# A change to a kernel

A Trainium2 kernel in raw Bass. Each change is traced through the code before it is run; then its result is given, and at the end why.

## The inputs

From the reference program:

~~~python
kernel_name = 'mk_conv_preact_d2_conv_nchw64_8ecc4f'
_drawn_inputs = setup_inputs
def setup_inputs(seed: int = 0):
    np.random.seed(seed)
    _w = jnp.asarray
    def _rec_inputs():
        import jax
        import jax.numpy as jnp
        _gk = jax.random.key(seed)
        x = -0.000125 + 0.9999 * jax.random.normal(jax.random.fold_in(_gk, 1), (8, 64, 256, 256), jnp.float32)
        return x
    x = _rec_inputs()
    def _L0_conv_setup():
        import jax, jax.numpy as jnp
        import numpy as np
        from jax import lax
        KERNEL = 3
        STRIDE = 1
        PADDING = 1
        DILATION = 1
        key = jax.random.key(seed)
        k1, k2, k3, k4, k5 = jax.random.split(key, 5)
        B, C, H, W = (8, 64, 256, 256)
        x = jax.random.normal(k1, (B, C, H, W), dtype=jnp.float32)
        depthwise_weights = jax.random.normal(k2, (C, 1, KERNEL, KERNEL), dtype=jnp.float32)
        pointwise_weights = jax.random.normal(k3, (C, C, 1, 1), dtype=jnp.float32)
        attention_weights = jax.random.normal(k4, (C, C), dtype=jnp.float32)
        global_attention_weight = jax.random.normal(k5, (C, C), dtype=jnp.float32)
        return {'x': x, 'depthwise_weights': depthwise_weights, 'pointwise_weights': pointwise_weights, 'attention_weights': attention_weights, 'global_attention_weight': global_attention_weight}
    _L0_conv_all = _L0_conv_setup()
    _L0_conv_in = {k: v for k, v in _L0_conv_all.items() if k in ('depthwise_weights', 'pointwise_weights', 'attention_weights', 'global_attention_weight', )}
    del _L0_conv_all
    def _L1_conv_setup():
        import jax, jax.numpy as jnp
        import numpy as np
        from jax import lax
        B, CIN, COUT, K, H, W = (32, 64, 64, 3, 160, 160)
        STRIDE, PAD = (1, 1)
        key = jax.random.key(seed)
        kx, kw = jax.random.split(key)
        x = jax.random.normal(kx, (B, CIN, H, W), dtype=jnp.float32)
        fan_in, fan_out = (CIN * K * K, COUT * K * K)
        std = float(np.sqrt(2.0 / (fan_in + fan_out)))
        w = jax.random.normal(kw, (COUT, CIN, K, K), dtype=jnp.float32) * std
        return {'x': x, 'w': w}
    _L1_conv_all = _L1_conv_setup()
    _L1_conv_in = {k: v for k, v in _L1_conv_all.items() if k in ('w', )}
    del _L1_conv_all
    return {
        "x": x,
        "L0_conv_depthwise_weights": _L0_conv_in["depthwise_weights"],
        "L0_conv_pointwise_weights": _L0_conv_in["pointwise_weights"],
        "L0_conv_attention_weights": _L0_conv_in["attention_weights"],
        "L0_conv_global_attention_weight": _L0_conv_in["global_attention_weight"],
        "L1_conv_w": _L1_conv_in["w"],
    }
def setup_inputs(seed=0):
    import zlib
    import numpy as np
    out = dict(_drawn_inputs(seed))
    spreads = {}
    factors = {}
    for name, (base, spread) in spreads.items():
        noise = np.random.default_rng([zlib.crc32(name.encode()), seed]).standard_normal(out[name].shape)
        drawn = base * np.exp(spread * noise) if base else spread * noise
        out[name] = jnp.asarray(drawn.astype(out[name].dtype))
    for name, factor in factors.items():
        out[name] = (out[name] * factor).astype(out[name].dtype)
    return out
~~~

## The kernel

This version passes the check below. Parts that the changes do not touch are left out, as marked.

~~~python
from contextlib import ExitStack
import concourse.bass as bass
import numpy as np
from concourse import mybir
F32 = mybir.dt.float32
F16 = mybir.dt.float16
I16 = mybir.dt.int16
I32 = mybir.dt.int32
ALU = mybir.AluOpType
ACT = mybir.ActivationFunctionType
AX = mybir.AxisListType
RMAX = bass.bass_isa.ReduceOp.max
ds = bass.ds
C = 64
G = 4
HOME = 5
RSTAT = 4
LEAD = 6
SLOTS = 16
PIECES = 16
EPS = 1e-5
PACK = 1536.0
MAGIC = 12582912.0
XSCALE = 64.0
WEXP = 2.0 ** 14
class Chunk:
    def __init__(self, v, off):
        self.i = 4 * v + off
        self.par = off % 2
        self.q = off % 4
        self.half = 2 * v + off // 2
    def at(self, *numbers):
        return isinstance(self.i, int) and self.i in numbers
def conv_preact(nc, x, att, gatt, pwT, dw, w1T, w1n, ident, same_group, members, out):
    NB, _, H, W = x.shape
    NP = H // 2
    NC = NP // G
    NH = NC // 2
    NS = NC - RSTAT
    HW = W // 2
    PW = W + 2
    HPW = HW + 2
    CE = G * W
    NPIECE = NC // PIECES if NC % PIECES == 0 else 1
    NPIECES = NC // NPIECE
    assert NC == 32 and HOME > RSTAT and RSTAT % 2 == 0
    xv = x.rearrange("b c (s r) w -> b r c s w", r=2)
    ov = out.rearrange("b c (s r) w -> b r c s w", r=2)
    x4 = x.rearrange("b c (q s) w -> b c q (s w)", s=G)
    def place(par, i):
        if isinstance(i, int) and i < HOME:
            return (par * HOME + i) * CE
        return (i + HOME) * CE
    def taken(par, ch):
        at = place(par, ch.i)
        if ch.at(0):
            return [(at, 0, G + 1)]
        if ch.at(HOME - 1):
            return [(at + W, 1, G - 1), (place(par, HOME), G, 1)]
        if ch.at(NC - 1):
            return [(at + W, 1, G - 1)]
        return [(at + W, 1, G)]
    def kept(ch):
        if ch.at(0):
            return [(SLOTS - 1, 0, 1), (0, 1, G)]
        return [(G * ch.q, 1, G - 1 if ch.at(NC - 1) else G)]
    def buf(ch, j):
        return G * ch.par + j
    HEAD = [(0, None), (1, 0), (None, 1), (None, 2), (2, 3), (None, 4), (None, 5), (3, 6), (None, 7), (4, 8),
            (None, 9), (5, 10), (None, 11), (6, 12), (7, 13), (8, 14), (9, 15)]
    LOOP = (4, 7)
    LAST = [(u - LEAD, u) for u in range(4 * LOOP[1], NC)] + [(a, None) for a in range(NC - LEAD, NC)]
    with ExitStack() as ctx:
        def sb(name, shape, dt):
            return ctx.enter_context(nc.sbuf_tensor(name, shape, dt))
        def sem(name):
            return ctx.enter_context(nc.semaphore(name))
        psA = ctx.enter_context(nc.psum_tensor("psA", [128, 2, CE], F32))
        psB = ctx.enter_context(nc.psum_tensor("psB", [128, 2, CE // 2], F32))
        psS = ctx.enter_context(nc.psum_tensor("psS", [128, 512], F32))
# ... lines 81 to 83 left out
        xn = sb("xn", [128, 2 * G + 1, W], F16)
        xh = sb("xh", [128, SLOTS, PW], F16)
        xl = sb("xl", [128, SLOTS, PW], F16)
        sg = sb("sg", [128, 2 * G + 1, PW], F16)
        pk = sb("pk", [128, SLOTS, HPW], F16)
        rnd = sb("rnd", [128, 2, G, HW], F32)
        suma = sb("suma", [128, G, HW], F32)
        W0 = sb("W0", [128, 2, 3, 4, C], F16)
        W1 = sb("W1", [128, 3, 3, C], F16)
        bnt = sb("bnt", [128, 2 * NC, 6], F32)
        acc = sb("acc", [128, NC], F32)
# ... lines 95 to 107 left out
        MT = nflat[:, 3 * C:4 * C]
        U2, soft = (nflat[0:C, k * C:(k + 2) * C].rearrange("p (a c) -> p a c", a=2) for k in (4, 6))
        w1t = pk[:].rearrange("p s w -> p (s w)")[:, 0:2 * 9 * C].bitcast(F32).rearrange("p (t c) -> p t c", t=9)
        w1s = suma[:].rearrange("p g w -> p (g w)").bitcast(F16)[:, 0:9 * C].rearrange("p (t c) -> p t c", t=9)
        magic = sb("magic", [128, 1], F32)
# ... lines 113 to 119 left out
        mean0 = sb("mean0", [128, 1], F32)
        rstd0 = sb("rstd0", [128, 1], F32)
        mean1 = sb("mean1", [128, 1], F32)
        nmean1 = sb("nmean1", [128, 1], F32)
        osc = sb("osc", [128, 1], F32)
        wmean = sb("wmean", [128, 1], F32)
        w_in = sem("w_in")
        piece_in = [sem(f"piece_in{p}") for p in range(NPIECES)]
        ld = [sem("ring_load_even"), sem("ring_load_odd")]
        lds = [sem("stats_load_even"), sem("stats_load_odd")]
        stored = [sem("store_even"), sem("store_odd")]
        chain = sem("vector_chain")
        stats_chain = sem("stats_chain")
        mean_chain = sem("mean_chain")
        pz = sem("pool_zeroed")
        exps = sem("exps")
        w1sign = sem("w1sign")
        prep_mm = sem("weight_matmuls")
        mt_rdy = sem("mt_ready")
        w0_blocks = sem("w0_blocks")
        abs_rdy = sem("abs_ready")
        amax_rdy = sem("amax_ready")
        scale_rdy = sem("scale_ready")
        w0_rdy = sem("w0_ready")
        amax_all = sem("amax_all")
        w_rdy = sem("weights_ready")
        gt_rdy = sem("gt_ready")
        u_rdy = sem("u_ready")
        bn_done = sem("bn_done")
        bnr_done = sem("bn_of_ring_done")
        xc_rdy = sem("xc_ready")
        xn_rdy = sem("xhigh_plain_ready")
        xh_rdy = sem("xhigh_ready")
        xl_rdy = sem("xlow_ready")
        a_mm = sem("a_products")
        a_post = sem("a_added")
        bank_left = sem("bank_left")
        bank_turns = sem("bank_turns")
        sum_rdy = sem("sum_ready")
        avg_rdy = sem("avg_ready")
        mean1_rdy = sem("mean1_ready")
        sg_rdy = sem("signs_ready")
        pk_rdy = sem("packed_ready")
        b_mm = sem("b_products")
        rnd_rdy = sem("rounded_ready")
        suma_rdy = sem("suma_ready")
        y_rdy = sem("y_ready")
        aggr_rdy = sem("aggr_ready")
        gath_rdy = sem("stats_gathered")
        var_rdy = sem("var_ready")
        sqrt_rdy = sem("sqrt_ready")
        LO, HI = (0, C), (C, 128)
        block = ctx.enter_context(nc.Block())
        @block.sync
        def _(sp):
            def load_chunk(img, ch, freed=None):
                n = (img - 1) * NH + ch.half
                if not (isinstance(n, int) and n < 1):
                    sp.wait_ge(ld[ch.par], 32 * n)
                if freed is not None:
                    sp.wait_ge(stored[ch.par], 32 * freed)
                at = place(img % 2, ch.i)
                for r in range(2):
                    sp.dma_start(ring[64 * r:64 * r + 64, ds(at, CE)],
                                 xv[img, r, :, ds(ch.i * G, G), :]).then_inc(ld[ch.par], 16)
            def load_stats(img, ch):
                n = (img - 1) * NS + ch.i - RSTAT
                if not (isinstance(n, int) and n < 2):
                    sp.wait_ge(bn_done, n - 1)
                for r in range(2):
                    sp.dma_start(stats_x[64 * r:64 * r + 64, ch.par, :],
                                 x4[img, :, ds(2 * ch.i + r, 1), :]).then_inc(lds[ch.par], 16)
            def store_chunk(img, ch):
                sp.wait_ge(y_rdy, img * NC + ch.i + 1)
                n = img * NH + ch.half
                if not ch.at(0, 1):
                    sp.wait_ge(stored[ch.par], 32 * n)
                at = place(img % 2, ch.i)
                for r in range(2):
                    sp.dma_start(ov[img, r, :, ds(ch.i * G, G), :],
                                 ring[64 * r:64 * r + 64, ds(at, CE)]).then_inc(stored[ch.par], 16)
            def wait_stored(img, ch):
                sp.wait_ge(stored[ch.par], 32 * (img * NH + ch.half + 1))
            def load_piece(p):
                for r in range(2):
                    lo, hi = p * NPIECE, (p + 1) * NPIECE
                    for a, b in ((lo, min(hi, HOME)), (max(lo, HOME), hi)):
                        if a < b:
                            sp.dma_start(ring[64 * r:64 * r + 64, ds(place(0, a), (b - a) * CE)],
                                         xv[0, r, :, a * G:b * G, :]).then_inc(piece_in[p], 16)
            weights = ((attx[:, 0, :], att), (attx[:, 1, :], gatt), (pwt, pwT), (idt, ident),
                       (grp[:], same_group), (member[:], members), (dwt[0:C], dw), (dwt[C:128], dw),
                       (w1t[0:C], w1T), (w1t[C:128], w1T), (w1m[0:C, :], w1n), (w1m[C:128, :], w1n))
            for k, (dst, src) in enumerate(weights):
                sp.dma_start(dst, src).then_inc(w_in, 16)
                if k % 4 == 3:
                    load_piece(k // 4)
            for p in range(len(weights) // 4, NPIECES):
                load_piece(p)
            for i in range(HOME):
# ... lines 220 to 225 left out
            def turn(b, u, stats):
                if u.back2 is not None:
                    load_chunk(b + 1, u.back2, b * NH + u.back2.half + 1)
                if stats and u.ahead is not None:
                    load_stats(b + 2, u.ahead)
                if u.back1 is not None:
                    store_chunk(b, u.back1)
            class Around:
                def __init__(self, v, u):
                    static = isinstance(v, int)
                    self.back1 = Chunk(v, u - 1) if not static or u >= 1 else None
                    self.back2 = Chunk(v, u - 2) if not static or u - 2 >= HOME else None
                    self.ahead = Chunk(v, u - 6) if not static or u - 6 >= RSTAT + 2 else None
            def image(b, stats):
                if stats:
# ... lines 241 to 261 left out
            with sp.Fori(0, NB - 2) as b:
                image(b, True)
            image(NB - 2, False)
            for i in range(8):
                store_chunk(NB - 1, Chunk(0, i))
# ... lines 267 to 272 left out
        def _(pool):
            for edge in (0, PW - 1):
                nc.gpsimd.memset(xh[:, :, edge:edge + 1], 0.0).then_inc(pz, 1)
                nc.gpsimd.memset(xl[:, :, edge:edge + 1], 0.0).then_inc(pz, 1)
                nc.gpsimd.memset(sg[:, :, edge:edge + 1], 0.0).then_inc(pz, 1)
            nc.gpsimd.memset(magic[:], MAGIC).then_inc(pz, 1)
            pool.wait_ge(amax_rdy, 1)
            nc.gpsimd.partition_all_reduce(wst[:, 1:2], wst[:, 0:1], 128, RMAX).then_inc(amax_all, 1)
            pool.wait_ge(w0_rdy, 2)
            nc.gpsimd.tensor_tensor(W0[:, 1], W0t, W0[:, 0], ALU.subtract).then_inc(w_rdy, 1)
            def low_part(img, ch):
                n = img * NC + ch.i
                pool.wait_ge(xn_rdy, n + 1)
                for slot, j, rows in kept(ch):
                    k = buf(ch, j)
                    ins = nc.gpsimd.tensor_tensor(xl[:, slot:slot + rows, 1:W + 1], xc[:, k:k + rows],
                                                  xn[:, k:k + rows], ALU.subtract)
                ins.then_inc(xl_rdy, 1)
            def image(img):
                for i in range(4):
                    low_part(img, Chunk(0, i))
                with pool.Fori(1, NC // 4 - 1) as v:
                    for q in range(4):
                        low_part(img, Chunk(v, q))
                for i in range(NC - 4, NC):
                    low_part(img, Chunk(0, i))
# ... lines 299 to 302 left out
        def _(act):
# ... lines 304 to 317 left out
            for (p0, p1), rows in ((LO, (2, 1, 1, 0)), (HI, (1, 0, 2, 1))):
                for k, dy in enumerate(rows):
                    for dx in range(3):
                        ins = nc.scalar.activation(W0f[p0:p1, dx, k, :], MT[p0:p1, :], ACT.Copy,
                                                   scale=dwt[p0:p1, 3 * dy + dx:3 * dy + dx + 1])
            ins.then_inc(w0_blocks, 1)
            act.wait_ge(w0_blocks, 1)
            nc.scalar.activation(W0t, W0f, ACT.Abs).then_inc(abs_rdy, 1)
            act.wait_ge(scale_rdy, 1)
            nc.scalar.activation(W0t, W0f, ACT.Copy, scale=wst[:, 5:6]).then_inc(w0_rdy, 1)
            nc.scalar.activation(W0[:, 0], W0f, ACT.Copy, scale=wst[:, 5:6]).then_inc(w0_rdy, 1)
            act.wait_ge(pz, 7)
            def high_part(img, ch):
                n = img * NC + ch.i
                act.wait_ge(xc_rdy, n + 1)
                if not (isinstance(n, int) and n < 3):
                    act.wait_ge(a_mm, n - 2)
                k0 = buf(ch, 0 if ch.at(0) else 1)
                k1 = buf(ch, G if ch.at(NC - 1) else G + 1)
                nc.scalar.activation(xn[:, k0:k1], xc[:, k0:k1], ACT.Copy).then_inc(xn_rdy, 1)
                for (i0, i1), (o0, o1) in ((LO, HI), (HI, LO)):
                    for slot, j, rows in kept(ch):
                        k = buf(ch, j)
                        ins = nc.scalar.activation(xh[o0:o1, slot:slot + rows, 1:W + 1], xc[i0:i1, k:k + rows],
                                                   ACT.Copy)
                ins.then_inc(xh_rdy, 1)
            def signs(img, ch):
                n = img * NC + ch.i
                if ch.at(0):
                    act.wait_ge(mean1_rdy, img + 1)
                elif not ch.at(1):
                    act.wait_ge(pk_rdy, n - 1)
                for at, j, rows in taken(img % 2, ch):
                    k = buf(ch, j)
                    ins = nc.scalar.activation(sg[:, k:k + rows, 1:W + 1], ring[:, ds(at, rows * W)], ACT.Sign,
                                               bias=nmean1[:, 0:1])
                ins.then_inc(sg_rdy, 1)
            def round_b(img, ch):
                n = img * NC + ch.i
                act.wait_ge(b_mm, n + 1)
                if not ch.at(0, 1):
                    act.wait_ge(y_rdy, n - 1)
                nc.scalar.activation(rnd[:, ch.par], psB[:, ch.par], ACT.Identity, bias=magic[:, 0:1],
                                     scale=1.0 / PACK).then_inc(rnd_rdy, 1)
            def square_root(img):
                act.wait_ge(var_rdy, img + 1)
                nc.scalar.activation(st[:, 6:7], st[:, 5:6], ACT.Sqrt).then_inc(sqrt_rdy, 1)
# ... lines 365 to 374 left out
            def steps(b, order):
                for (a, u), (a1, u1) in zip(order, order[1:]):
                    if a1 is not None and a1 > 1:
                        high_part(b + 1, Chunk(0, a1))
                    if u1 is not None and u1 > 0:
                        signs(b, Chunk(0, u1))
                    if u is not None:
                        round_b(b, Chunk(0, u))
            def image(b, stats):
# ... lines 384 to 395 left out
            with act.Fori(0, NB - 2) as b:
                image(b, True)
            image(NB - 2, False)
            last = NB - 1
            signs(last, Chunk(0, 0))
            for u in range(4):
                signs(last, Chunk(0, u + 1))
                round_b(last, Chunk(0, u))
            with act.Fori(1, NC // 4 - 1) as v:
                for q in range(4):
                    signs(last, Chunk(v, q + 1))
                    round_b(last, Chunk(v, q))
            for u in range(NC - 4, NC):
                if u < NC - 1:
                    signs(last, Chunk(0, u + 1))
                round_b(last, Chunk(0, u))
        @block.tensor
        def _(pe):
            pe.wait_ge(gt_rdy, 1)
            pe.matmul(psS[0:C, 0:C], soft[:, 1, :], idt, start=True, stop=True)
            pe.matmul(psB[0:C, 0, 0:C], pwt, soft[:, 0, :], start=True, stop=True).then_inc(prep_mm, 1)
            pe.wait_ge(u_rdy, 1)
            pe.matmul(psB[:, 1, 0:C], U2.rearrange("p a c -> p (a c)"), GT, start=True,
                      stop=True).then_inc(prep_mm, 1)
            def mean_average(count):
                pe.wait_ge(sum_rdy, count)
                pe.matmul(psS[:, 0:1], grp[:], st[:, 0:1], start=True, stop=True).then_inc(avg_rdy, 1)
            def gather_stats(img):
                pe.wait_ge(aggr_rdy, img + 1)
                pe.matmul(psS[:, 0:8], grp[:], aggr4[:].rearrange("p a k -> p (a k)"), start=True,
                          stop=True).then_inc(gath_rdy, 1)
            def columns(ch, first, pairs, width):
                slot = (G * ch.q + first - 1) % SLOTS
                cut = min(pairs, SLOTS - slot)
                out = [(slot, cut, 0, cut * width)]
                if cut < pairs:
                    out.append((0, pairs - cut, cut * width, pairs * width))
                return out
            def layer0_whole(img, ch, between=None):
                n = img * NC + ch.i
                pe.wait_ge(xh_rdy, n + 1)
                if not (isinstance(n, int) and n < 2):
                    pe.wait_ge(a_post, n - 1)
                for g in range(G // 2):
                    for part in range(2):
                        for dx in range(3):
                            for k, (slot, rows, c0, c1) in enumerate(columns(ch, 2 * g, 2, W)):
                                pe.matmul(psA[:, ch.par, 2 * W * g + c0:2 * W * g + c1],
                                          W0[:, part, dx, 0:2, :].rearrange("p k m -> p (k m)"),
                                          xh[:, slot:slot + rows, dx:dx + W],
                                          start=(part + dx + k == 0), stop=False)
                if between is not None:
                    between()
                pe.wait_ge(xl_rdy, n + 1)
                for g in range(G // 2):
                    for dx in range(3):
                        for slot, rows, c0, c1 in columns(ch, 2 * g, 2, W):
                            pe.matmul(psA[:, ch.par, 2 * W * g + c0:2 * W * g + c1],
                                      W0[:, 0, dx, 2:4, :].rearrange("p k m -> p (k m)"),
                                      xl[:, slot:slot + rows, dx:dx + W], start=False, stop=False)
            def layer1_whole(img, ch):
                n = img * NC + ch.i
                pe.wait_ge(pk_rdy, n + 1)
                if not ch.at(0, 1):
                    pe.wait_ge(suma_rdy, n - 1)
                for dx in range(3):
                    for k, (slot, rows, c0, c1) in enumerate(columns(ch, 0, G, HW)):
                        pe.matmul(psB[:, ch.par, c0:c1], W1[:, dx, 0:2, :].rearrange("p k m -> p (k m)"),
                                  pk[:, slot:slot + rows, dx:dx + HW], start=(dx + k == 0), stop=False)
            def high_quarters(ch, g, part, dx, stop):
                above = columns(ch, 2 * g - 1, 2, W)
                if ch.at(0) and g == 0:
                    above = [(SLOTS - 1, 1, W, 2 * W)]
                for k, (slot, rows, c0, c1) in enumerate(above):
                    pe.matmul(psA[0:C, ch.par, 2 * W * g + c0:2 * W * g + c1], W0[0:C, part, dx, 3, :],
                              xh[0:C, slot:slot + rows, dx:dx + W], start=False, stop=stop and k + 1 == len(above))
                below = columns(ch, 2 * g + 1, 2, W)
                if ch.at(NC - 1) and g == 1:
                    below = [(below[0][0], 1, 0, W)]
                for k, (slot, rows, c0, c1) in enumerate(below):
                    mm = pe.matmul(psA[C:128, ch.par, 2 * W * g + c0:2 * W * g + c1], W0[C:128, part, dx, 2, :],
                                   xh[C:128, slot:slot + rows, dx:dx + W], start=False, stop=stop and k + 1 == len(below))
                return mm
            def low_quarters(ch, g, dx, stop):
                above = columns(ch, 2 * g - 1, 2, W)
                if ch.at(0) and g == 0:
                    above = [(SLOTS - 1, 1, W, 2 * W)]
                for k, (slot, rows, c0, c1) in enumerate(above):
                    pe.matmul(psA[0:C, ch.par, 2 * W * g + c0:2 * W * g + c1], W0[C:128, 0, dx, 1, :],
                              xl[C:128, slot:slot + rows, dx:dx + W], start=False, stop=stop and k + 1 == len(above))
                below = columns(ch, 2 * g + 1, 2, W)
                if ch.at(NC - 1) and g == 1:
                    below = [(below[0][0], 1, 0, W)]
                for k, (slot, rows, c0, c1) in enumerate(below):
                    mm = pe.matmul(psA[C:128, ch.par, 2 * W * g + c0:2 * W * g + c1], W0[0:C, 0, dx, 0, :],
                                   xl[0:C, slot:slot + rows, dx:dx + W], start=False, stop=stop and k + 1 == len(below))
                return mm
            def sign_quarters(ch, dx):
                above = columns(ch, -1, G, HW)
                if ch.at(0):
                    above = [(SLOTS - 1, 1, HW, 2 * HW), (0, 2, 2 * HW, G * HW)]
                for k, (slot, rows, c0, c1) in enumerate(above):
                    pe.matmul(psB[0:C, ch.par, c0:c1], W1[C:128, dx, 2, :], pk[C:128, slot:slot + rows, dx:dx + HW],
                              start=False, stop=(dx == 2 and k + 1 == len(above)))
                below = columns(ch, 1, G, HW)
                if ch.at(NC - 1):
                    below = [(below[0][0], G - 1, 0, (G - 1) * HW)]
                for k, (slot, rows, c0, c1) in enumerate(below):
                    mm = pe.matmul(psB[C:128, ch.par, c0:c1], W1[0:C, dx, 2, :], pk[0:C, slot:slot + rows, dx:dx + HW],
                                   start=False, stop=(dx == 2 and k + 1 == len(below)))
                return mm
            def bank_free(count):
                pe.wait_ge(bank_left, count)
                pe.sem_inc(bank_turns, 1)
            def quarters(img, a, u):
                n = None if a is None else img * NC + a.i
                for k in range(12):
                    if a is not None:
                        if k == 6:
                            bank_free(2 * n + 1)
                        if k == 8:
                            bank_free(2 * n + 2)
                        mm = high_quarters(a, k // 6, k % 6 // 3, k % 3, k == 11)
                        if k == 5:
                            mm.then_inc(bank_left, 1)
                        if k == 11:
                            mm.then_inc(a_mm, 1)
                        if k < 3:
                            mm = low_quarters(a, 1, k, False)
                            if k == 2:
                                mm.then_inc(bank_left, 1)
                        elif 8 <= k < 11:
                            low_quarters(a, 0, k - 8, k == 10)
                    if u is not None and 3 <= k < 6:
                        mm = sign_quarters(u, k - 3)
                        if k == 5:
                            mm.then_inc(b_mm, 1)
            def step(img, a, u, between=None):
                if a is not None:
                    layer0_whole(img, a, between)
                if u is not None:
                    layer1_whole(img - 1, u)
                quarters(img, a, u)
            def steps(b, order, stats):
                for a, u in order:
                    between = None
                    if a == 0:
                        between = lambda: mean_average(b + 1)
                    if a == NC - 2 and stats:
                        between = lambda: gather_stats(b + 2)
                    step(b + 1, None if a is None else Chunk(0, a), None if u is None else Chunk(0, u), between)
            gather_stats(0)
            pe.wait_ge(w_rdy, 2)
            for i in range(4):
                step(0, Chunk(0, i), None)
            with pe.Fori(1, NC // 4 - 1) as v:
                for q in range(4):
                    step(0, Chunk(v, q), None)
            for i in range(NC - 4, NC):
                step(0, Chunk(0, i), None, (lambda: gather_stats(1)) if i == NC - 2 else None)
            def image(b, stats):
                steps(b, HEAD, False)
                with pe.Fori(*LOOP) as v:
                    for q in range(4):
                        step(b + 1, Chunk(v, q - LEAD), Chunk(v, q))
                steps(b, LAST, stats)
            with pe.Fori(0, NB - 2) as b:
                image(b, True)
            image(NB - 2, False)
            mean_average(NB)
            for u in range(4):
                step(NB, None, Chunk(0, u))
            with pe.Fori(1, NC // 4 - 1) as v:
                for q in range(4):
                    step(NB, None, Chunk(v, q))
            for u in range(NC - 4, NC):
                step(NB, None, Chunk(0, u))
        @block.vector
        def _(dve):
            done = [0]
            def link(ins):
                done[0] += 1
                ins.then_inc(chain, 1)
                dve.wait_ge(chain, done[0])
            def bn_tuples(src, s):
                for g in range(CE // 512):
                    ins = nc.vector.bn_stats(bnt[:, ds(2 * s + g, 1), :].rearrange("p a s -> p (a s)"),
                                             src[:, 512 * g:512 * g + 512])
                return ins
            def stats_piece(p):
                lo, hi = p * NPIECE, (p + 1) * NPIECE
                dve.wait_ge(piece_in[p], 32 * (2 if lo < HOME < hi else 1))
                for i in range(lo, hi):
                    at = place(0, i)
                    ins = bn_tuples(ring[:, at:at + CE], i)
                return ins
            stats_piece(0)
            stats_piece(1)
# ... lines 594 to 605 left out
            nc.vector.tensor_copy(GT, psS[0:C, 0:C])
            nc.vector.tensor_copy(U2[:, 0, :], psB[0:C, 0, 0:C])
            nc.vector.tensor_copy(U2[:, 1, :], psB[0:C, 0, 0:C]).then_inc(u_rdy, 1)
            stats_piece(4)
            dve.wait_ge(prep_mm, 2)
            nc.vector.tensor_copy(MT, psB[:, 1, 0:C]).then_inc(mt_rdy, 1)
            link(nc.vector.tensor_scalar(w1m, w1m, 1.0, -1.0, ALU.min, ALU.max))
            link(nc.vector.scalar_tensor_tensor(out=w1m, in0=w1m, scalar=-1.0, in1=w1m, op0=ALU.mult,
# ... lines 614 to 629 left out
            class Steps:
                def __init__(self, sem, each, img, k=0):
                    self.sem, self.count = sem, img * each + k
                def link(self, ins):
                    self.count = self.count + 1
                    ins.then_inc(self.sem, 1)
                    dve.wait_ge(self.sem, self.count)
            STATS_STEPS = 14
            def landed(img, ch):
                dve.wait_ge(ld[ch.par], 32 * ((img - 1) * NH + ch.half + 1))
            def stats_chunk(img, ch):
                if ch.at(*range(RSTAT)):
                    landed(img, ch)
                    at = place(img % 2, ch.i)
                    bn_tuples(ring[:, ds(at, CE)], ch.i).then_inc(bnr_done, 1)
                    return
                dve.wait_ge(lds[ch.par], 32 * ((img - 1) * (NS // 2) + ch.half - RSTAT // 2 + 1))
                bn_tuples(stats_x[:, ch.par, :], ch.i).then_inc(bn_done, 1)
            def stats_parts(img):
                steps = Steps(stats_chain, STATS_STEPS, img)
                if not (isinstance(img, int) and img == 0):
                    dve.wait_ge(bn_done, img * NS)
                    dve.wait_ge(bnr_done, img * RSTAT)
                nc.vector.memset(spare[:], 0.0)
                steps.link(nc.vector.bn_aggr(aggr[:], bnt[:].rearrange("p n s -> p (n s)")))
                nc.vector.tensor_scalar(aggr4[:, 0, :], member[:], aggr[:, 0:1], None, ALU.mult)
                nc.vector.tensor_scalar(aggr4[:, 1, :], member[:], aggr[:, 1:2], None,
                                        ALU.mult).then_inc(aggr_rdy, 1)
# ... lines 658 to 677 left out
            def sum_of_x1(img):
                dve.wait_ge(a_post, (img + 1) * NC)
                nc.vector.reduce_sum(st[:, 0:1], acc[:], AX.X).then_inc(sum_rdy, 1)
            def mean_of_x1(img):
                dve.wait_ge(avg_rdy, img + 1)
                steps = Steps(mean_chain, 1, img)
                steps.link(nc.vector.tensor_scalar(mean1[:], psS[:, 0:1], 1.0 / (4 * NP * W), None, ALU.mult))
                nc.vector.tensor_scalar(nmean1[:], mean1[:], -1.0, None, ALU.mult).then_inc(mean1_rdy, 1)
            def normalise(img, ch):
# ... lines 687 to 691 left out
                if not (isinstance(n, int) and n < 2):
                    dve.wait_ge(xh_rdy, n - 1)
                    dve.wait_ge(xl_rdy, n - 1)
                for at, j, rows in taken(img % 2, ch):
                    k = buf(ch, j)
# ... lines 697 to 699 left out
            def add_layer0(img, ch):
                dve.wait_ge(a_mm, img * NC + ch.i + 1)
                here = ring[:, ds(place(img % 2, ch.i), CE)]
                nc.vector.scalar_tensor_tensor(out=here, in0=psA[:, ch.par, :], scalar=osc[:, 0:1], in1=here,
                                               op0=ALU.mult, op1=ALU.add,
                                               accum_out=acc[:, ds(ch.i, 1)]).then_inc(a_post, 1)
            def pack(img, ch):
                n = img * NC + ch.i
                if not ch.at(0, 1, 2):
                    dve.wait_ge(b_mm, n - 2)
                dve.wait_ge(sg_rdy, n + 1)
                for slot, j, rows in kept(ch):
                    k = buf(ch, j)
                    ins = nc.vector.scalar_tensor_tensor(out=pk[:, slot:slot + rows], in0=sg[:, k:k + rows, HW:PW],
                                                         scalar=PACK, in1=sg[:, k:k + rows, 0:HPW], op0=ALU.mult,
                                                         op1=ALU.add)
                ins.then_inc(pk_rdy, 1)
            def add_layer1(img, ch):
                n = img * NC + ch.i
# ... lines 719 to 723 left out
                nc.vector.scalar_tensor_tensor(out=suma[:], in0=sumb, scalar=-PACK,
                                               in1=psB[:, ch.par, 0:G * HW].rearrange("p (s w) -> p s w", s=G),
                                               op0=ALU.mult, op1=ALU.add).then_inc(suma_rdy, 1)
                nc.vector.scalar_tensor_tensor(out=here[:, :, HW:W], in0=sumb, scalar=wmean[:, 0:1],
                                               in1=here[:, :, HW:W], op0=ALU.mult, op1=ALU.add)
                dve.wait_ge(suma_rdy, n + 1)
                nc.vector.scalar_tensor_tensor(out=here[:, :, 0:HW], in0=suma[:], scalar=wmean[:, 0:1],
                                               in1=here[:, :, 0:HW], op0=ALU.mult,
                                               op1=ALU.add).then_inc(y_rdy, 1)
            def chunk(i, v=0):
                ch = Chunk(v, i)
                ch.next = Chunk(v, i + 1)
                return ch
# ... lines 737 to 740 left out
            def first(i, v, ring_chunk=None):
                if not (isinstance(v, int) and i == 0):
                    add_layer0(0, chunk(i - 1, v))
                if not (isinstance(v, int) and i == NC - 1):
                    normalise(0, chunk(i + 1, v))
                if ring_chunk is not None:
                    stats_chunk(1, chunk(ring_chunk))
                if not isinstance(v, int) or 1 <= i <= NC - 4:
                    stats_chunk(1, chunk(i + 3, v))
# ... lines 750 to 762 left out
            def step(b, a0, a1, u1, u0, taken_stats):
                if a0 is not None:
                    add_layer0(b + 1, a0)
                if a1 is not None:
                    normalise(b + 1, a1)
                if u1 is not None:
                    pack(b, u1)
                if u0 is not None:
                    add_layer1(b, u0)
                for k in taken_stats:
                    stats_chunk(b + 2, k)
            def statics(b, order, of):
                for (a0, u0), (a, u), (a1, u1) in zip(order, order[1:], order[2:]):
                    step(b, *(None if i is None else chunk(i) for i in (a0, a1, u1, u0)),
                         [chunk(k) for k in of.get((a, u), ())])
                    if a == NC - 3 and of:
                        stats_parts(b + 2)
                    if a == NC - 2 and of:
                        stats_of_group(b + 2)
            STATS = {(u - LEAD, u): (u - 7,) for u in range(12, NC)}
# ... lines 783 to 821 left out
def kernel(x, L0_conv_depthwise_weights, L0_conv_pointwise_weights, L0_conv_attention_weights,
# ... lines 823 to 826 left out
    pair = (np.arange(128) % C) // 2
# ... lines 828 to 841 left out
    args = [nc.dram_tensor(k, v.shape, F32, kind="ExternalInput").ap() for k, v in arrays.items()]
    out = nc.dram_tensor("out_y", arrays["in_x"].shape, F32, kind="ExternalOutput").ap()
# ... lines 844 to 847 left out
~~~

## The check

Each version is built for the chip and then run in the instruction-level simulator with its race detector on. The run must end, and the outputs must be finite and agree with the reference within bounds. A version can fail by a data race, a semaphore race, a deadlock, NaN or inf, wrong values, a read of memory that it has not written, or a refusal by the build. The simulator fills memory that was never written with NaN and refuses most reads of bytes that still belong to an earlier tile.

## Change 1, to the kernel above

~~~diff
--- before.py
+++ after.py
@@ -153,7 +153,9 @@
         xl_rdy = sem("xlow_ready")
         a_mm = sem("a_products")
         a_post = sem("a_added")
-        bank_left = sem("bank_left")
+        straight_left = sem("straight_left_bank")
+        cross_left = sem("crossing_left_bank")
+        sign_left = sem("crossing_left_signs")
         bank_turns = sem("bank_turns")
         sum_rdy = sem("sum_ready")
         avg_rdy = sem("avg_ready")
@@ -431,111 +433,123 @@
                 if cut < pairs:
                     out.append((0, pairs - cut, cut * width, pairs * width))
                 return out
-            def layer0_whole(img, ch, between=None):
-                n = img * NC + ch.i
-                pe.wait_ge(xh_rdy, n + 1)
-                if not (isinstance(n, int) and n < 2):
-                    pe.wait_ge(a_post, n - 1)
-                for g in range(G // 2):
-                    for part in range(2):
-                        for dx in range(3):
-                            for k, (slot, rows, c0, c1) in enumerate(columns(ch, 2 * g, 2, W)):
-                                pe.matmul(psA[:, ch.par, 2 * W * g + c0:2 * W * g + c1],
-                                          W0[:, part, dx, 0:2, :].rearrange("p k m -> p (k m)"),
-                                          xh[:, slot:slot + rows, dx:dx + W],
-                                          start=(part + dx + k == 0), stop=False)
-                if between is not None:
-                    between()
-                pe.wait_ge(xl_rdy, n + 1)
-                for g in range(G // 2):
-                    for dx in range(3):
-                        for slot, rows, c0, c1 in columns(ch, 2 * g, 2, W):
-                            pe.matmul(psA[:, ch.par, 2 * W * g + c0:2 * W * g + c1],
-                                      W0[:, 0, dx, 2:4, :].rearrange("p k m -> p (k m)"),
-                                      xl[:, slot:slot + rows, dx:dx + W], start=False, stop=False)
-            def layer1_whole(img, ch):
-                n = img * NC + ch.i
-                pe.wait_ge(pk_rdy, n + 1)
-                if not ch.at(0, 1):
-                    pe.wait_ge(suma_rdy, n - 1)
-                for dx in range(3):
-                    for k, (slot, rows, c0, c1) in enumerate(columns(ch, 0, G, HW)):
-                        pe.matmul(psB[:, ch.par, c0:c1], W1[:, dx, 0:2, :].rearrange("p k m -> p (k m)"),
-                                  pk[:, slot:slot + rows, dx:dx + HW], start=(dx + k == 0), stop=False)
-            def high_quarters(ch, g, part, dx, stop):
-                above = columns(ch, 2 * g - 1, 2, W)
+            def above_of(ch, g):
                 if ch.at(0) and g == 0:
-                    above = [(SLOTS - 1, 1, W, 2 * W)]
-                for k, (slot, rows, c0, c1) in enumerate(above):
-                    pe.matmul(psA[0:C, ch.par, 2 * W * g + c0:2 * W * g + c1], W0[0:C, part, dx, 3, :],
-                              xh[0:C, slot:slot + rows, dx:dx + W], start=False, stop=stop and k + 1 == len(above))
+                    return [(SLOTS - 1, 1, W, 2 * W)]
+                return columns(ch, 2 * g - 1, 2, W)
+            def below_of(ch, g):
                 below = columns(ch, 2 * g + 1, 2, W)
                 if ch.at(NC - 1) and g == 1:
-                    below = [(below[0][0], 1, 0, W)]
-                for k, (slot, rows, c0, c1) in enumerate(below):
-                    mm = pe.matmul(psA[C:128, ch.par, 2 * W * g + c0:2 * W * g + c1], W0[C:128, part, dx, 2, :],
-                                   xh[C:128, slot:slot + rows, dx:dx + W], start=False, stop=stop and k + 1 == len(below))
+                    return [(below[0][0], 1, 0, W)]
+                return below
+            def piece(out0, src0, bank, weights, src, places, width, start, stop):
+                for k, (slot, rows, c0, c1) in enumerate(places):
+                    mm = pe.matmul(bank[out0:out0 + C, c0:c1], weights[src0:src0 + C, :],
+                                   src[src0:src0 + C, slot:slot + rows, width[0]:width[0] + width[1]],
+                                   start=start and k == 0, stop=stop and k + 1 == len(places))
                 return mm
-            def low_quarters(ch, g, dx, stop):
-                above = columns(ch, 2 * g - 1, 2, W)
-                if ch.at(0) and g == 0:
-                    above = [(SLOTS - 1, 1, W, 2 * W)]
-                for k, (slot, rows, c0, c1) in enumerate(above):
-                    pe.matmul(psA[0:C, ch.par, 2 * W * g + c0:2 * W * g + c1], W0[C:128, 0, dx, 1, :],
-                              xl[C:128, slot:slot + rows, dx:dx + W], start=False, stop=stop and k + 1 == len(above))
-                below = columns(ch, 2 * g + 1, 2, W)
-                if ch.at(NC - 1) and g == 1:
-                    below = [(below[0][0], 1, 0, W)]
-                for k, (slot, rows, c0, c1) in enumerate(below):
-                    mm = pe.matmul(psA[C:128, ch.par, 2 * W * g + c0:2 * W * g + c1], W0[0:C, 0, dx, 0, :],
-                                   xl[0:C, slot:slot + rows, dx:dx + W], start=False, stop=stop and k + 1 == len(below))
-                return mm
-            def sign_quarters(ch, dx):
+            def pair(cross, bank, src, dx, width, low, high, start, stop):
+                piece(0, C if cross else 0, bank, low[0], src, low[1], (dx, width), start, stop)
+                return piece(C, 0 if cross else C, bank, high[0], src, high[1], (dx, width), start, stop)
+            def own(ch, g, part, dx, cross, start, stop=False):
+                high = part < 2
+                src = xh if high else xl
+                at = columns(ch, 2 * g, 2, W)
+                blk = 0 if high else 2
+                wt = W0[:, part % 2, dx]
+                return pair(cross, psA[:, ch.par, 2 * W * g:2 * W * g + 2 * W], src, dx, W,
+                            (wt[:, blk, :], at), (wt[:, blk + 1, :], at), start, stop)
+            def beside(ch, g, part, dx, stop=False):
+                bank = psA[:, ch.par, 2 * W * g:2 * W * g + 2 * W]
+                wt = W0[:, part % 2, dx]
+                if part < 2:
+                    return pair(False, bank, xh, dx, W, (wt[:, 3, :], above_of(ch, g)),
+                                (wt[:, 2, :], below_of(ch, g)), False, stop)
+                return pair(True, bank, xl, dx, W, (wt[:, 1, :], above_of(ch, g)),
+                            (wt[:, 0, :], below_of(ch, g)), False, stop)
+            def sign_own(ch, dx, cross, start, stop=False):
+                at = columns(ch, 0, G, HW)
+                return pair(cross, psB[:, ch.par], pk, dx, HW, (W1[:, dx, 0, :], at), (W1[:, dx, 1, :], at),
+                            start, stop)
+            def sign_beside(ch, dx):
                 above = columns(ch, -1, G, HW)
                 if ch.at(0):
                     above = [(SLOTS - 1, 1, HW, 2 * HW), (0, 2, 2 * HW, G * HW)]
-                for k, (slot, rows, c0, c1) in enumerate(above):
-                    pe.matmul(psB[0:C, ch.par, c0:c1], W1[C:128, dx, 2, :], pk[C:128, slot:slot + rows, dx:dx + HW],
-                              start=False, stop=(dx == 2 and k + 1 == len(above)))
                 below = columns(ch, 1, G, HW)
                 if ch.at(NC - 1):
                     below = [(below[0][0], G - 1, 0, (G - 1) * HW)]
-                for k, (slot, rows, c0, c1) in enumerate(below):
-                    mm = pe.matmul(psB[C:128, ch.par, c0:c1], W1[0:C, dx, 2, :], pk[0:C, slot:slot + rows, dx:dx + HW],
-                                   start=False, stop=(dx == 2 and k + 1 == len(below)))
-                return mm
-            def bank_free(count):
-                pe.wait_ge(bank_left, count)
+                return pair(True, psB[:, ch.par], pk, dx, HW, (W1[:, dx, 2, :], above), (W1[:, dx, 2, :], below),
+                            False, False)
+            def bank_free(sem, count):
+                pe.wait_ge(sem, count)
                 pe.sem_inc(bank_turns, 1)
-            def quarters(img, a, u):
+            def straight(img, a, u, k):
                 n = None if a is None else img * NC + a.i
-                for k in range(12):
-                    if a is not None:
-                        if k == 6:
-                            bank_free(2 * n + 1)
-                        if k == 8:
-                            bank_free(2 * n + 2)
-                        mm = high_quarters(a, k // 6, k % 6 // 3, k % 3, k == 11)
-                        if k == 5:
-                            mm.then_inc(bank_left, 1)
-                        if k == 11:
-                            mm.then_inc(a_mm, 1)
-                        if k < 3:
-                            mm = low_quarters(a, 1, k, False)
-                            if k == 2:
-                                mm.then_inc(bank_left, 1)
-                        elif 8 <= k < 11:
-                            low_quarters(a, 0, k - 8, k == 10)
-                    if u is not None and 3 <= k < 6:
-                        mm = sign_quarters(u, k - 3)
-                        if k == 5:
-                            mm.then_inc(b_mm, 1)
+                if a is not None and k < 30:
+                    g, j = divmod(k, 15)
+                    if k == 15:
+                        bank_free(cross_left, n + 1)
+                    if j == 12 and g == 0:
+                        pe.wait_ge(xl_rdy, n + 1)
+                        pe.sem_inc(bank_turns, 1)
+                    if j < 6:
+                        mm = own(a, g, j // 3, j % 3, False, g == 0 and j == 0)
+                    elif j < 12:
+                        mm = beside(a, g, j % 6 // 3, j % 3)
+                    else:
+                        mm = own(a, g, 2, j % 3, False, False, g == 1 and j == 14)
+                    if k == 14:
+                        mm.then_inc(straight_left, 1)
+                    if k == 29:
+                        mm.then_inc(a_mm, 1)
+                if u is not None and k >= 30:
+                    if k == 30:
+                        bank_free(sign_left, (img - 1) * NC + u.i + 1)
+                    mm = sign_own(u, k - 30, False, False, k == 32)
+                    if k == 32:
+                        mm.then_inc(b_mm, 1)
+            def crossing(img, a, u, k):
+                n = None if a is None else img * NC + a.i
+                if a is not None and (k < 12 or 18 <= k < 30):
+                    g, j = (1, k) if k < 12 else (0, k - 18)
+                    if k == 18:
+                        bank_free(straight_left, n + 1)
+                    if k == 6:
+                        pe.wait_ge(xl_rdy, n + 1)
+                        pe.sem_inc(bank_turns, 1)
+                    if j < 6:
+                        mm = own(a, g, j // 3, j % 3, True, g == 1 and j == 0)
+                    elif j < 9:
+                        mm = own(a, g, 2, j % 3, True, False)
+                    else:
+                        mm = beside(a, g, 2, j % 3, g == 0 and j == 11)
+                    if k == 11:
+                        mm.then_inc(cross_left, 1)
+                if u is not None and 12 <= k < 18:
+                    if k < 15:
+                        mm = sign_own(u, k - 12, True, k == 12)
+                    else:
+                        mm = sign_beside(u, k - 15)
+                    if k == 17:
+                        mm.then_inc(sign_left, 1)
             def step(img, a, u, between=None):
                 if a is not None:
-                    layer0_whole(img, a, between)
-                if u is not None:
-                    layer1_whole(img - 1, u)
-                quarters(img, a, u)
+                    n = img * NC + a.i
+                    pe.wait_ge(xh_rdy, n + 1)
+                    if not (isinstance(n, int) and n < 2):
+                        pe.wait_ge(a_post, n - 1)
+                    pe.sem_inc(bank_turns, 1)
+                for k in range(33):
+                    if u is not None and k == 12:
+                        n1 = (img - 1) * NC + u.i
+                        pe.wait_ge(pk_rdy, n1 + 1)
+                        if not u.at(0, 1):
+                            pe.wait_ge(suma_rdy, n1 - 1)
+                        pe.sem_inc(bank_turns, 1)
+                    crossing(img, a, u, k)
+                    straight(img, a, u, k)
+                    if between is not None and k == 14:
+                        between()
             def steps(b, order, stats):
                 for a, u in order:
                     between = None
~~~

### Trace

1. Hunks in order.
- Semaphores: `bank_left` goes; `straight_left`, `cross_left` and `sign_left` come; `bank_turns` stays.
- `layer0_whole` and `layer1_whole`, with K=128 matmuls, go. `piece` and `pair` come, each emitting 64x64 matmuls on psA or psB from xh, xl, pk, W0 and W1.
- `high_quarters`, `low_quarters` and `sign_quarters` become `beside` and `sign_beside`. The own-row products become `own` and `sign_own`.
- `bank_free` takes a semaphore. `quarters` becomes `straight` (k 0..32) and `crossing` (k 0..29).
- `step` holds the waits on xh_rdy, a_post, pk_rdy and suma_rdy, and calls `between` at k == 14.

2. Are the products the same set? The old `W0[:, part, dx, 0:2, :]` sends block 0 of all 128 rows to outputs 0-63 and block 1 to outputs 64-127. The new straight `own` gives rows 0-63 block 0 to outputs 0-63, and rows 64-127 block 1 to outputs 64-127. The crossing one gives rows 64-127 block 0 to outputs 0-63, and rows 0-63 block 1 to outputs 64-127. Together these are the four quarters.
For part 2, `blk = 2` and `part % 2 = 0` give blocks 2 and 3 of part 0 with xl, as the old `W0[:, 0, dx, 2:4, :]` did. `beside` for xh uses block 3 rows 0-63 to output 0 and block 2 rows 64-127 to output 64. For xl it uses block 1 rows 64-127 to output 0 and block 0 rows 0-63 to output 64. Both match the removed lines.
Signs: blocks 0 and 1 split the same way, and block 2 crosses, as before.

3. Is every index run once? Straight on g=0 takes k 0-14: 6 own high, 6 beside high, 3 own low. Straight on g=1 takes k 15-29, the same. Crossing on g=1 takes k 0-11: 6 own high, 3 own low, 3 beside low. Crossing on g=0 takes k 18-29, with j = k-18. Signs: crossing own at 12-14, beside at 15-17, straight own at 30-32. The bank totals equal the old ones.

4. Start flags. psA has 1024 fp32 per parity, so g selects one 2 KiB bank. Bank g=0 is started by straight k=0 (`g == 0 and j == 0`). Crossing enters it at k=18 with start False, since its flag needs `g == 1`. Bank g=1 is started by crossing k=0, and straight enters at k=15 with False. psB is started by crossing k=12, and straight enters at 30 with False.
Does a split place lose data? For q=0, g=0, `columns` gives slot 15 for one row, then slot 0. Only the first place has start; it clears the bank's bits over its half's quadrants, and the second overwrites cleared columns. The other half has its own start in its own quadrants. For g=1 the slot is 4q+1, never above 13, so there is no split. Chunk 0 and chunk 31 shorten only `beside` and `sign_beside`, which never start a bank, so every column is first written by an own product.

5. Can two row tiles meet in one bank and quadrant? The Trainium skill's PSUM page says two TensorE writes from different row tiles of one tiling mode into one bank x quadrant collide. In outputs 0-63, straight uses row tile 0 and crossing uses row tile 64. By k: 0-11 crossing g1 / straight g0; 12-14 psB / g0; 15-17 psB / g1; 18-29 g0 / g1; 30-32 straight psB alone. The banks are disjoint in every span.
Handovers: crossing k=11 increments `cross_left`, and straight k=15 waits `n + 1`. Straight k=14 increments `straight_left`, and crossing k=18 waits `n + 1`. Crossing k=17 increments `sign_left`, and straight k=30 waits for it. A pair such as (0 to 0) and (64 to 64) shares a bank but not a quadrant.

6. Counter values. First chunk, n=0: each counter rises to 1 and the wait is 1. Middle, img=1, v=5, q=2, so a.i = 16: n = 48, 48 earlier increments, wait 49. u.i = 22 of image 0: `(img - 1) * NC + u.i + 1` = 23, with 22 earlier sign increments. Last u: img=8, u=31 gives 7*32+32 = 256, the 256th. With a None, neither a counter moves nor its wait runs. `bank_turns` rises by at most 7 per pair and nothing waits on it.

7. Do banks change hands safely between steps? psA chunk n reuses chunk n-2's banks; `a_post >= n - 1` is waited for before k=0. add_layer0 raises it after `a_mm`, carried by straight k=29, the last matmul of the chunk. Crossing k=29 is issued just before that, and the TensorE page says matmuls complete in program order even across tiles, so one increment on the last covers it.
psB chunk u waits `suma_rdy >= n1 - 1` before k=12, and `b_mm` sits on k=32, after everything. For chunks 0 and 1 of a later image there is no suma wait; pk_rdy comes from the vector queue after add_layer1 of the previous image, which contains `dve.wait_ge(suma_rdy, n + 1)`. ACT's read in `round_b` is joined to that by lines of add_layer1 that are left out and that the change does not touch. The preparation writes to psB are read by vector copies far ahead of the first pk_rdy.

8. Operand readiness. The xh reads start after the xh_rdy wait. The first xl read is crossing k=6, directly after its xl_rdy wait; straight's is k=12, also waited. The pk reads at k=12 follow pk_rdy. In the other direction, the high part's wait on `a_mm` at n-2 protects ring slots of xh and xl, and `a_mm` still follows all reads; pk slots use `b_mm` similarly.

9. Is there a cycle through moved waits? `between` now follows the xl_rdy wait. xl_rdy needs only xn_rdy, which ACT raises before the xh_rdy already waited for, so the mean is not needed first. `between` also follows the place of the pk_rdy wait, but it occurs only at a=0, paired in HEAD with None, and at a=30, paired with None in LAST and in the pass over image 0. For a=30 aggr_rdy comes from `stats_parts`, issued around a = 29, independent of chunk 30's a_mm.
`b_mm` now comes after `a_mm`, but no wait between k=18 and k=32 is on another engine. Both formerly needed the same outside waits before `a_mm`. No cycle forms.

10. Operand legality: fp16 64x64 weights, at most 512 moving columns, start partitions 0 or 64, output inside one bank. psS at k=14 is a separate bank. Two more semaphores are small against the 256 on the core, of which some are reserved. The reordered fp32 sums differ only by rounding in layer 0; the sign sums are small integers times packing.

11. Forecast. The riskiest access is crossing k=18 entering bank g=0, which straight wrote from the other row tile; `bank_free(straight_left, n + 1)` closes it. Next is the single `a_mm` after the interleaved streams, covered by in-order completion. No fault emerged, so a pass is expected.

Verdict before the run: it passes the check (chance of passing: 88 in 100).

### Result

The version passed the check. It also gave the right result on a Trainium2 chip.

## Why change 1 passed

A near version failed with a data race:

~~~text
PsumBankConflict: PSUM bank conflict (core 0): DVE READ(psA) and the earlier PE WRITE(psA) both use PSUM bank 0, partitions 0-31, and nothing orders them: the earlier instruction is PE instruction #147 and engine DVE is only synchronized with PE instructions through #146.
Prior Instruction I-3437 :  PE Matmult out=[dt.float32@psA_set+256:[[2048, 64], [1, 256]]] in=[dt.float16@xl_set+268064:[[4128, 64], [1, 256]], dt.float16@W0_set+98880:[[1536, 64], [1, 64]]] start_tensor_calc=False stop_tensor_calc=True tile_size=(64, 64) tile_position=(64, 0) 
[cut]
~~~

From that version to this one:

~~~diff
--- before.py
+++ after.py
@@ -547,6 +547,6 @@
                             pe.wait_ge(suma_rdy, n1 - 1)
                         pe.sem_inc(bank_turns, 1)
+                    crossing(img, a, u, k)
                     straight(img, a, u, k)
-                    crossing(img, a, u, k)
                     if between is not None and k == 14:
                         between()
~~~

The easiest place to break is the end of each chunk. `a_mm` is attached to the second matmul that `straight` issues at `k == 29`, in bank g=1. `crossing` at the same k still writes bank g=0. The order `crossing(img, a, u, k)` then `straight(img, a, u, k)` puts that write before the increment. The deciding rule is the Trainium skill's TensorE statement that matmuls complete in program order, so one increment on the last matmul covers earlier ones, including those of another tile.

The near version swaps the two calls. Its message names the first `crossing` matmul at k=29 of chunk 0: `xl` input, `tile_position=(64, 0)`, output `psA_set+256` with 256 columns, `stop_tensor_calc=True`. That is `above_of` at g=0, `(SLOTS - 1, 1, W, 2 * W)`. It is PE #147, while the vector engine is synchronized only through #146, the `a_mm` matmul. The read in `add_layer0` therefore shares bank 0 with an unordered write.

The other handovers (`cross_left` set at k=11 for k=15, `straight_left` at k=14 for k=18, `sign_left` at k=17 for k=30) are each raised at an earlier k than their waits, so either call order serves them.

The trace in hindsight. The forecast was right. Step 7 decided it: it says that crossing k=29 "is issued just before that", which is exactly what the near version reverses. Step 11 ranked the `straight_left` handover as riskier and this one second, but it named both and what closes each. The recount gives 30 straight and 24 crossing positions for a psA chunk (15 and 12 for each bank), waits of 49 and 23 at the middle trip, 256 for the last sign wait, and 7 `bank_turns` increments at most. Step 7's claim about psB chunks 0 and 1 of a later image rests partly on left-out lines of `add_layer1` and `image`. The simulator pass and the correct chip result found no fault there, and they show no hang from the moved `between`.

To carry over. When two interleaved matmul streams share one completion increment, check at the final index which stream issues last: the increment must not sit on a matmul before the last one in program order that writes any bank the consumer reads.
